# Gated graph layers, relational messages and top-two expert mixing over nodes

A Trainium2 kernel in raw Bass, and a series of changes to it. Each change is traced through the code, then its result is given.

The kernel runs as a sequence of phases: three gated graph layers, a router, routed experts, a relational message phase with a second router, and a final mix of expert results. In each phase every engine has its own instruction stream, and only counted semaphores order one stream against another. In `relational`, tokens go through in groups of four tiles, and each engine runs its list of stages once per step `s`: a stage with delay `d` handles group `s - d`, with `p` alternating between 0 and 1. PE turns rows over and multiplies into PSUM banks such as `RL`, `SC` and `GB`; the scalar engine writes the high halves of split operands and empties some banks; the vector engine writes the low halves, the normalised rows and the scores; GPSIMD takes the inverse roots. On a semaphore that rises once per group, a value of `g + 1` means that group `g` has passed a stage, so a wait for `g` covers the group before.

## The inputs

The reference program's inputs, by name, type and shape:

~~~text
x: float32 [128, 64, 128]
adj: int32 [128, 64, 64]
nodemask: float32 [128, 64]
L0_gnn_weight: float32 [3, 128, 128]
L0_gnn_w_ih: float32 [384, 128]
L0_gnn_w_hh: float32 [384, 128]
L0_gnn_b_ih: float32 [384]
L0_gnn_b_hh: float32 [384]
L0_ffn_Wg: float32 [8, 128]
L0_ffn_bg: float32 [8]
L0_ffn_W1: float32 [8, 512, 128]
L0_ffn_b1: float32 [8, 512]
L0_ffn_W2: float32 [8, 128, 512]
L0_ffn_b2: float32 [8, 128]
L1_gnn_W_fwd: float32 [128, 128]
L1_gnn_W_bwd: float32 [128, 128]
L1_gnn_W_loop: float32 [128, 128]
L1_gnn_Wg_fwd: float32 [128, 128]
L1_gnn_Wg_bwd: float32 [128, 128]
L1_gnn_Wg_loop: float32 [128, 128]
L1_gnn_b_fwd: float32 [39, 128]
L1_gnn_b_bwd: float32 [39, 128]
L1_gnn_b_loop: float32 [1, 128]
L1_gnn_bg_fwd: float32 [39, 128]
L1_gnn_bg_bwd: float32 [39, 128]
L1_gnn_bg_loop: float32 [1, 128]
L1_ffn_Wr: float32 [128, 8]
L1_ffn_br: float32 [8]
L1_ffn_ln_g: float32 [8, 128]
L1_ffn_ln_b: float32 [8, 128]
L1_ffn_W1: float32 [8, 128, 512]
L1_ffn_b1: float32 [8, 512]
L1_ffn_W2: float32 [8, 512, 128]
L1_ffn_b2: float32 [8, 128]
~~~

## The kernel

This version passes the check below. Parts that the changes do not touch are left out, as marked.

~~~python
from contextlib import ExitStack
import concourse.bass as bass
from concourse import mybir
F32 = mybir.dt.float32
F16 = mybir.dt.float16
I32 = mybir.dt.int32
ALU = mybir.AluOpType
ACT = mybir.ActivationFunctionType
AX_X = mybir.AxisListType.X
P = 128
NODES = 64
E = 8
HID = 512
CH = HID // P
LAYERS = 3
GT = 4
GW = GT * P
BLK = 512
RING = 3
RELS = 39
AS = 16.0
WS = 64.0
PS = AS * WS
EPS = 1e-5
BIG = 3.0e38
def flat(ap):
    return ap.rearrange("p a b -> p (a b)")
def wait_from(eng, sem, value):
    if not isinstance(value, int) or value > 0:
        eng.wait_ge(sem, value)
def turns(eng, n, step):
    step(0)
    with eng.Fori(1, n) as i:
        step(i)
def program(nc, ins, out):
    TOK = ins["x"].shape[0] * NODES
    NT = TOK // P
    NG = NT // GT
    NBLK = 2 * TOK // BLK + E - 1
    NBLK += -NBLK % RING
    PAIRS = NG // 2
    x_v = ins["x"].rearrange("(t g) n d -> (g n) t d", g=2)
    out_v = out.rearrange("(t g) n d -> (g n) t d", g=2)
    adj_v = ins["adj"].rearrange("(t g) s n -> (g s) t n", g=2)
    with ExitStack() as ctx:
        def sb(name, shape, dt, c=ctx):
            return c.enter_context(nc.sbuf_tensor(name, shape, dt))
        slots = nc.dram_tensor("slots", [NBLK * BLK, 2 * P], F16).ap()
        results = nc.dram_tensor("results", [NBLK * BLK, P], F32).ap()
        X = sb("X", [P, NT, P], F32)
        ADJ = sb("ADJ", [P, NT, NODES], I32)
        MASK = sb("MASK", [P, NT, P], F16)
        W1 = sb("W1", [P, 2, E * HID], F16)
        W2 = sb("W2", [P, 2, E * CH * P], F16)
        ROWS = sb("ROWS", [P, NT, 2 * P], F16)
        ident = sb("ident", [P, P], F16)
        identf = sb("identf", [P, P], F32)
        before = sb("before", [P, P], F16)
        ones = sb("ones", [P, P], F16)
        ones16 = sb("ones16", [1, P], F16)
        hold = sb("hold", [P, 1], F32)
        mhalf = sb("mhalf", [P, GT], F32)
        revidx = sb("revidx", [P, E], F32)
        WHH = sb("WHH", [P, 2, 3 * P], F16)
        WIH = sb("WIH", [P, LAYERS, 2, 3 * P], F16)
        WREL = sb("WREL", [P, 3, 2, 2 * P], F16)
        WGATE = sb("WGATE", [P, 2, 2, E], F16)
        VT = sb("VT", [P, 96], F32)
# ... lines 69 to 72 left out
        S = sb("S", [P, NT, E], F32)
        prob = sb("prob", [P, 2, NT], F32)
        pos = sb("pos", [P, 2, NT], I32)
        owner = sb("owner", [P, NBLK], I32)
        general = sb("general", [P, 1], I32)
        C_B1A, C_B1B, C_LNG, C_LNB, C_IH, C_HH, C_WG = 0, 32, 64, 72, 80, 83, 86
        NV = C_WG + E
        banks = [ctx.enter_context(nc.psum_tensor(f"bank{i}", [P, 512], F32)) for i in range(8)]
        dma_sems = [ctx.enter_context(nc.semaphore(f"indexed{i}")) for i in range(8)]
# ... lines 82 to 108 left out
def setup(nc, ins, k):
    X, ADJ, MASK, W1, W2, ROWS = k["X"], k["ADJ"], k["MASK"], k["W1"], k["W2"], k["ROWS"]
    banks, VT, NT, NBLK = k["banks"], k["VT"], k["NT"], k["NBLK"]
    ident, identf = k["ident"], k["identf"]
    with ExitStack() as ctx:
        def sb(name, shape, dt):
            return ctx.enter_context(nc.sbuf_tensor(name, shape, dt))
        def sem(name):
            return ctx.enter_context(nc.semaphore(name))
        V = sb("V", [P, P], F32)
        SM = sb("SM", [P, 15, P], F32)
        ST = sb("ST", [P, 12, P], F32)
# ... lines 121 to 129 left out
        STG = sb("STG", [P, E * HID], F32)
        SPL = ROWS[:, :, :].rearrange("p t c -> p (t c)")[:, 0:2 * E * HID].rearrange("p (s n) -> p s n", s=2)
# ... lines 132 to 146 left out
            def small(dst, src):
                sp.dma_start(dst, src).then_inc(loaded, 16)
                nsmall[0] += 16
# ... lines 150 to 177 left out
        NSMALL = nsmall[0]
        @block.gpsimd
        def _(pool):
            pool.memset(zero[:, :], 0.0).then_inc(pchain, 1)
            pool.memset(ident[:, :], 0.0).then_inc(pchain, 1)
            pool.memset(identf[:, :], 0.0).then_inc(pchain, 1)
            pool.memset(k["before"][:, :], 0.0).then_inc(pchain, 1)
# ... lines 185 to 188 left out
            pool.wait_ge(pchain, 4)
            for m in (ident, identf):
                pool.affine_select(out=m[:, :], in_=m[:, :], compare_op=ALU.not_equal, fill=1.0, base=0,
                                   pattern=[[-1, P]], channel_multiplier=1).then_inc(consts, 1)
# ... lines 193 to 218 left out
        def _(pe):
# ... lines 220 to 227 left out
            for l in range(LAYERS):
                pe.matmul(banks[l][:, 0:3 * P], ST[:, 6 + l, :], flat(ST[:, 0:3, :]),
                          start=True, stop=True).then_inc(small_ps, 1)
            pe.wait_ge(small_sb, 7)
            for n in range(3):
                pe.matmul(banks[n][:, 0:P], SM[:, 9 + n, :], ST[:, 9 + n, :], start=True, stop=True)
                pe.transpose(banks[n][:, P:2 * P], SM[:, 9 + n, :], identf[:, :]).then_inc(small_ps, 1)
            for b in range(32):
# ... lines 236 to 239 left out
                for q in range(4):
                    n = (b % 8) * 4 + q
                    last = pe.transpose(banks[4 + b % 4][:, q * 64:(q + 1) * 64].bitcast(F16),
                                        SPL[:, b // 8 % 2, n * P:(n + 1) * P], ident[:, :])
                last.then_inc(t_ps, 1)
        @block.vector
        def _(dve):
            done = [0]
            def link(i):
                done[0] += 1
                i.then_inc(vchain, 1)
                dve.wait_ge(vchain, done[0])
            def split(hi, lo, src, scale):
                link(dve.tensor_scalar(hi, src, scale, None, ALU.mult))
                dve.scalar_tensor_tensor(out=lo, in0=src, scalar=scale, in1=hi, op0=ALU.mult, op1=ALU.subtract)
# ... lines 255 to 259 left out
            split(k["relbias"][:, 0, :], k["relbias"][:, 1, :], rbf[:, :], WS)
            split(k["WGATE"][:, 1, 0, :], k["WGATE"][:, 1, 1, :], wr[:, :], WS)
            dve.tensor_scalar(flat(k["gate_b"][:, :, :]), flat(gbf[:, :, :]), PS, None, ALU.mult)
            dve.wait_ge(small_ps, 1)
# ... lines 264 to 271 left out
            dve.tensor_scalar(k["gru_b"][:, 4:5], k["gru_b"][:, 1:2], -1.0, None, ALU.mult)
            split(k["WGATE"][:, 0, 0, :], k["WGATE"][:, 0, 1, :], VT[:, k["C_WG"]:k["C_WG"] + E], WS)
            split(k["WHH"][:, 0, :], k["WHH"][:, 1, :], flat(ST[:, 3:6, :]), WS)
            for l in range(LAYERS):
# ... lines 276 to 296 left out
def tile_of(buf, t):
    return flat(buf[:, bass.ds(t, 1), :])
def tiles_of(buf, t, n):
    return buf[:, bass.ds(t, n), :]
def passes(pe, out, lhs, rhs, start, stop):
    pe.matmul(out, lhs(0), rhs(0), start=start, stop=False, skip_group_check=True)
    pe.matmul(out, lhs(0), rhs(1), start=False, stop=False, skip_group_check=True)
    return pe.matmul(out, lhs(1), rhs(0), start=False, stop=stop, skip_group_check=True)
def part_norm(dve, k, x_of, st, mv, sems, n):
    stats_done, aggr_done, var_done = sems[0:3]
# ... lines 307 to 317 left out
def root(pool, k, mv, rstd, sems, n):
    pool.wait_ge(sems[2], n)
    pool.tensor_tensor(rstd[:, :], mv[:, :, 1], k["mhalf"][:, :], ALU.pow).then_inc(sems[3], 1)
def finish_norm(dve, x_of, out_of, mv, rstd, sems, n):
    dve.wait_ge(sems[3], n)
    for q in range(GT):
        i = dve.tensor_scalar(out_of(q), x_of(q), mv[:, q, 0:1], rstd[:, q:q + 1], ALU.subtract, ALU.mult)
    i.then_inc(sems[4], 1)
def lo_part(dve, out, src, hi):
    return dve.scalar_tensor_tensor(out=out, in0=src, scalar=AS, in1=hi, op0=ALU.mult, op1=ALU.subtract)
# ... lines 328 to 330 left out
    def step(s, j):
        for d, do in stages:
            if not isinstance(s, int) or 0 <= s - d < n:
                do(s - d, (j - d) % ring)
# ... lines 335 to 342 left out
def first_norm(nc, k):
    X, ROWS, NG = k["X"], k["ROWS"], k["NG"]
    with ExitStack() as ctx:
        def sb(name, shape):
            return [ctx.enter_context(nc.sbuf_tensor(f"n_{name}{p}", shape, F32)) for p in range(2)]
        norm, st, mv, rstd = sb("norm", [P, GT, P]), sb("st", [P, GT, 6]), sb("mv", [P, GT, 2]), sb("rstd", [P, GT])
        lns = [ctx.enter_context(nc.semaphore("n_" + n)) for n in ("stats", "aggr", "var", "rstd", "norm")]
        hi, lo = (ctx.enter_context(nc.semaphore("n_" + n)) for n in ("hi", "lo"))
# ... lines 351 to 353 left out
            def stats(g, p):
                part_norm(dve, k, lambda q: tile_of(X, GT * g + q), st[p], mv[p], lns, g + 1)
            def norms(g, p):
                wait_from(dve, hi, g - 1)
                finish_norm(dve, lambda q: tile_of(X, GT * g + q), lambda q: norm[p][:, q, :], mv[p], rstd[p], lns, g + 1)
            def los(g, p):
                dve.wait_ge(hi, g + 1)
                rows = tiles_of(ROWS, GT * g, GT)
                lo_part(dve, rows[:, :, P:2 * P], norm[p][:, :, :], rows[:, :, 0:P]).then_inc(lo, 1)
            staggered(dve, NG, 2, [(0, stats), (2, los), (1, norms)])
        @block.scalar
        def _(act):
            def his(g, p):
                act.wait_ge(lns[4], g + 1)
                act.activation(tiles_of(ROWS, GT * g, GT)[:, :, 0:P], norm[p][:, :, :], ACT.Copy, scale=AS).then_inc(hi, 1)
            staggered(act, NG, 2, [(0, his)])
        @block.gpsimd
        def _(pool):
            staggered(pool, NG, 2, [(0, lambda g, p: root(pool, k, mv[p], rstd[p], lns, g + 1))])
def gated_graph(nc, k):
    X, MASK, ROWS, WHH, WIH = k["X"], k["MASK"], k["ROWS"], k["WHH"], k["WIH"]
    ident, gru_b, banks, PAIRS = k["ident"], k["gru_b"], k["banks"], k["PAIRS"]
    with ExitStack() as ctx:
        def sb(name, shape, dt):
            return ctx.enter_context(nc.sbuf_tensor(name, shape, dt))
        def sem(name):
            return ctx.enter_context(nc.semaphore("a_" + name))
# ... lines 381 to 383 left out
        H = [sb(f"a_H{p}", [P, GW], F32) for p in two]
        agg = [sb(f"a_agg{p}", [P, 2, GW], F16) for p in two]
        R = [sb(f"a_R{p}", [P, GW], F32) for p in two]
        Z = [sb(f"a_Z{p}", [P, GW], F32) for p in two]
        Y = [sb(f"a_Y{p}", [P, GW], F32) for p in two]
        N = [sb(f"a_N{p}", [P, GW], F32) for p in two]
        T = [sb(f"a_T{p}", [P, GW], F32) for p in two]
# ... lines 391 to 397 left out
        AG, TR = banks[0:2], banks[2:4]
        BR, BZ, BH, BN = banks[4:8]
# ... lines 400 to 403 left out
        def _(pe):
            def h_parts(n, p):
                wait_from(pe, r_sb, n)
                passes(pe, BR[:, :], lambda s: WHH[:, s, 0:P], lambda s: hT[p][:, s, :], True, False)
                wait_from(pe, y_sb, n)
                passes(pe, BZ[:, :], lambda s: WHH[:, s, P:2 * P], lambda s: hT[p][:, s, :], True, False)
                wait_from(pe, t1, n)
                passes(pe, BH[:, :], lambda s: WHH[:, s, 2 * P:], lambda s: hT[p][:, s, :], True, True)
            def agg_parts(n, l, p):
                pe.wait_ge(agg_lo, n + 1)
                passes(pe, BR[:, :], lambda s: WIH[:, l, s, 0:P], lambda s: agg[p][:, s, :], False, True)\
                    .then_inc(r_ps, 1)
                wait_from(pe, t2, n)
# ... lines 417 to 438 left out
            def end(it, p):
                pe.wait_ge(h_lo, 6 * it + 5 + p)
                turn_over(AGh[p], p).then_inc(end_ps, 1)
# ... lines 442 to 480 left out
                    def back(p):
                        act.wait_ge(tok_ps, 4 * it + 2 * (l - 1) + p + 1)
                        act.activation(tok[p][:, :, :, :].rearrange("p s q d -> p (s q d)"), flat(TRh[p]),
                                       ACT.Copy).then_inc(tok_sb, 1)
                    def agg_part(p):
                        act.wait_ge(agg_ps, n + p + 1)
                        act.activation(agg[p][:, 0, :], AG[p][:, :], ACT.Copy).then_inc(agg_hi, 1)
# ... lines 488 to 496 left out
                    def new(p):
                        act.wait_ge(t2, n + p + 1)
                        act.activation(N[p][:, :], T[p][:, :], ACT.Tanh, bias=gru_b[:, 2:3], scale=1 / PS)\
                            .then_inc(n_sb, 1)
                    def hi(p):
                        act.wait_ge(h_new, n + p + 1)
                        act.activation(hT[p][:, 0, :], H[p][:, :], ACT.Copy).then_inc(h_hi, 1)
# ... lines 504 to 528 left out
                    def agg_part(p):
                        dve.wait_ge(agg_hi, n + p + 1)
                        dve.tensor_tensor(agg[p][:, 1, :], AG[p][:, :], agg[p][:, 0, :], ALU.subtract)\
                            .then_inc(agg_lo, 1)
# ... lines 533 to 547 left out
                    def lo(p):
                        dve.wait_ge(h_hi, n + p + 1)
                        dve.tensor_tensor(hT[p][:, 1, :], H[p][:, :], hT[p][:, 0, :], ALU.subtract).then_inc(h_lo, 1)
# ... lines 551 to 580 left out
def router(nc, k):
    X, ROWS, S, WGATE, NG, ident, banks = k["X"], k["ROWS"], k["S"], k["WGATE"], k["NG"], k["ident"], k["banks"]
    with ExitStack() as ctx:
        def sb(name, shape, dt=F32):
            return [ctx.enter_context(nc.sbuf_tensor(f"s_{name}{p}", shape, dt)) for p in range(2)]
        def sem(name):
            return ctx.enter_context(nc.semaphore("s_" + name))
# ... lines 588 to 591 left out
        TB, SC = banks[0:4], banks[4:6]
# ... lines 593 to 595 left out
            def stats(g, p):
                part_norm(dve, k, lambda q: tile_of(X, GT * g + q), st[p], mv[p], lns, g + 1)
            def norms(g, p):
                wait_from(dve, hi, g - 1)
                finish_norm(dve, lambda q: tile_of(X, GT * g + q), lambda q: norm[p][:, q, :], mv[p], rstd[p], lns, g + 1)
            def los(g, p):
                dve.wait_ge(hi, g + 1)
                rows = tiles_of(ROWS, GT * g, GT)
                lo_part(dve, rows[:, :, P:2 * P], norm[p][:, :, :], rows[:, :, 0:P]).then_inc(lo, 1)
            def scores(g, p):
                dve.wait_ge(s_ps, g + 1)
                dve.tensor_tensor(tiles_of(S, GT * g, GT), SC[p][:, 0:GT * E].rearrange("p (q e) -> p q e", e=E),
                                  k["gate_b"][:, 0:1, :].to_broadcast([P, GT, E]), ALU.add).then_inc(score, 1)
# ... lines 609 to 611 left out
            def his(g, p):
                act.wait_ge(lns[4], g + 1)
                act.activation(tiles_of(ROWS, GT * g, GT)[:, :, 0:P], norm[p][:, :, :], ACT.Copy, scale=AS).then_inc(hi, 1)
# ... lines 615 to 640 left out
        def _(pool):
            staggered(pool, NG, 2, [(0, lambda g, p: root(pool, k, mv[p], rstd[p], lns, g + 1))])
def route(nc, k, tag):
    S, prob, pos, owner, revidx, banks = k["S"], k["prob"], k["pos"], k["owner"], k["revidx"], k["banks"]
    NT, NBLK = k["NT"], k["NBLK"]
    with ExitStack() as ctx:
        def sb(name, shape, dt):
            return ctx.enter_context(nc.sbuf_tensor("r" + tag + name, shape, dt))
        def sem(name):
            return ctx.enter_context(nc.semaphore("r" + tag + name))
# ... lines 651 to 666 left out
        MAXB = NT * P // BLK
        block = ctx.enter_context(nc.Block())
        @block.gpsimd
        def _(pool):
            pool.iota(steps[:, :], pattern=[[1, 2 * NBLK]], base=0, channel_multiplier=0,
                      allow_small_or_imprecise_dtypes=True).then_inc(iota_done, 1)
        @block.vector
        def _(dve):
            done = [0]
            def link(i):
                done[0] += 1
                i.then_inc(chain, 1)
                dve.wait_ge(chain, done[0])
# ... lines 680 to 716 left out
            link(dve.tensor_tensor(ends[:, :, :],
                                   steps[:, 0:NBLK].rearrange("p (m o) -> p m o", o=1).to_broadcast([P, NBLK, E]),
                                   nblk[c][:, :].rearrange("p (o e) -> p o e", o=1).to_broadcast([P, NBLK, E]), ALU.is_ge))
            link(dve.tensor_reduce(who_b[:, :], ends[:, :, :], AX_X, ALU.add))
            dve.tensor_scalar(owner[:, :], who_b[:, :], float(E - 1), None, ALU.min)
            link(dve.tensor_tensor(nown[:, :], nblk[c][:, :], nown[:, :], ALU.subtract))
            link(dve.tensor_scalar(nown[:, :], nown[:, :], float(BLK), None, ALU.mult))
            link(dve.tensor_tensor(pre[a][:, :, :], pre[a][:, :, :], counts[:, :, :], ALU.subtract))
            link(dve.tensor_tensor(pre[a][:, :, :], pre[a][:, :, :], by_e(nown[:, :]), ALU.add))
# ... lines 726 to 732 left out
        def _(pe):
            pe.wait_ge(picked, 1)
            pe.matmul(banks[0][:, 0:NT * E], k["before"][:, :], flat(both[:, :, :]), start=True, stop=True)\
                .then_inc(ranked, 1)
            pe.matmul(banks[1][:, 0:NT * E], k["ones"][:, :], flat(both[:, :, :]), start=True, stop=True)\
                .then_inc(ranked, 1)
        @block.scalar
        def _(act):
            act.wait_ge(picked, 2)
            act.activation(prob[:, 0, :], gap[:, :], ACT.Sigmoid, scale=1 / PS)
            act.activation(prob[:, 1, :], gap[:, :], ACT.Sigmoid, scale=-1 / PS)
# ... lines 744 to 754 left out
def experts(nc, k, tag, func, b1_col, m):
    W1, W2, VT, b2rows, owner, banks, ident = (k[n] for n in ("W1", "W2", "VT", "b2rows", "owner", "banks", "ident"))
    NBLK = k["NBLK"]
    x_rows = k["slots"].rearrange("(b p r) c -> p b (r c)", p=P, r=BLK // P)
    y_rows = k["results"].rearrange("(b p r) c -> p b (r c)", p=P, r=BLK // P)
    with ExitStack() as ctx:
        def sb(name, shape, dt):
            return ctx.enter_context(nc.sbuf_tensor("e" + tag + name, shape, dt))
        def sem(name):
            return ctx.enter_context(nc.semaphore("e" + tag + name))
        ring = range(RING)
        xs = [sb(f"xs{j}", [P, GT, 2, P], F16) for j in ring]
        xT = [sb(f"xT{j}", [P, 2, BLK], F16) for j in ring]
        hf = [sb(f"hf{c}", [P, BLK], F32) for c in range(CH)]
        hs = [sb(f"hs{j}", [P, 2, CH, BLK], F16) for j in ring]
        ys = [sb(f"ys{j}", [P, BLK], F32) for j in ring]
        x_loaded = [sem(f"x_loaded{j}") for j in ring]
        y_stored = [sem(f"y_stored{j}") for j in ring]
        xT_ps, xT_sb, h_ps, h_f32, h_hi, h_lo, y_ps, y_sb = (
            sem(n) for n in ("xT_ps", "xT_sb", "h_ps", "h_f32", "h_hi", "h_lo", "y_ps", "y_sb"))
        HB, TB, YB = banks[0:4], banks[4], banks[5:8]
        TBh = TB[:, :].bitcast(F16).rearrange("p (s n) -> p s n", s=2)
        def rounds(eng, step):
            for j in ring:
                step(j, j, 0)
            with eng.Fori(1, NBLK // RING - 1) as i:
                for j in ring:
                    step(RING * i + j, j, i)
            for j in ring:
                step(NBLK - RING + j, j, NBLK // RING - 1)
        last = lambda b: isinstance(b, int) and b == NBLK - 1
        block = ctx.enter_context(nc.Block())
        @block.sync
        def _(sp):
            def load(b, j):
                sp.dma_start(xs[j][:, :, :, :].rearrange("p r s d -> p (r s d)"),
                             flat(x_rows[:, bass.ds(b, 1), :])).then_inc(x_loaded[j], 16)
            for j in ring:
                load(j, j)
            def step(b, j, i):
                if not (isinstance(b, int) and b + RING >= NBLK):
                    sp.wait_ge(xT_ps, b + 1)
                    load(b + RING, j)
# ... lines 798 to 800 left out
            for j in ring:
                sp.wait_ge(y_stored[j], 16 * (NBLK // RING))
        @block.tensor
        def _(pe):
            def turn_over(b, j, i):
                pe.wait_ge(x_loaded[j], 16 * (i + 1))
                wait_from(pe, xT_sb, b)
                for s in range(2):
                    for q in range(GT):
                        t = pe.transpose(TBh[:, s, q * P:(q + 1) * P], xs[j][:, q, s, :], ident[:, :])
                t.then_inc(xT_ps, 1)
            def up(b, j, e):
                pe.wait_ge(xT_sb, b + 1)
                for c in range(CH):
                    wait_from(pe, h_f32, 4 * b + c - 3)
                    passes(pe, HB[c][:, :], lambda s: W1[:, s, bass.ds(e * HID + c * P, P)],
                           lambda s: xT[j][:, s, :], True, True).then_inc(h_ps, 1)
            def down(b, j, e):
                wait_from(pe, y_sb, b - RING + 1)
                for q in range(GT):
                    o = YB[j][:, q * P:(q + 1) * P]
                    for s in range(2):
                        pe.matmul(o, k["ones16"][:, :], b2rows[:, m, s, bass.ds(e * P, P)],
                                  start=(q == 0 and s == 0), stop=False, skip_group_check=True)
                pe.wait_ge(h_lo, 4 * b + 4)
                for q in range(GT):
# ... lines 827 to 831 left out
            def who(b):
                return pe.value_load(owner[0:1, bass.ds(b, 1)], min_val=0, max_val=E - 1)
# ... lines 834 to 836 left out
            def step(b, j, i):
                if not last(b):
                    up(b + 1, (j + 1) % RING, who(b + 1))
                if not (isinstance(b, int) and b >= NBLK - 2):
                    turn_over(b + 2, (j + 2) % RING, i + (j + 2) // RING)
                down(b, j, who(b))
# ... lines 843 to 853 left out
                def hi(c):
                    act.wait_ge(h_f32, 4 * b + c + 1)
                    act.activation(hs[j][:, 0, c, :], hf[c][:, :], ACT.Copy, scale=AS).then_inc(h_hi, 1)
# ... lines 857 to 863 left out
        def _(dve):
            def turned(b, j):
                dve.wait_ge(xT_ps, b + 1)
                wait_from(dve, h_ps, 4 * (b - RING + 1))
                dve.tensor_copy(flat(xT[j][:, :, :]), flat(TBh)).then_inc(xT_sb, 1)
            def lo(b, j, c):
                dve.wait_ge(h_hi, 4 * b + c + 1)
                dve.scalar_tensor_tensor(out=hs[j][:, 1, c, :], in0=hf[c][:, :], scalar=AS, in1=hs[j][:, 0, c, :],
                                         op0=ALU.mult, op1=ALU.subtract).then_inc(h_lo, 1)
# ... lines 873 to 877 left out
            def step(b, j, i):
                for c in range(CH):
                    if c == 2 and not (isinstance(b, int) and b >= NBLK - 2):
                        turned(b + 2, (j + 2) % RING)
                    if not last(b):
# ... lines 883 to 887 left out
def second_weights(nc, ins, k):
    W1, W2, VT, MASK, ADJ, banks, ROWS, NT = (k[n] for n in ("W1", "W2", "VT", "MASK", "ADJ", "banks", "ROWS", "NT"))
    with ExitStack() as ctx:
        def sem(name):
            return ctx.enter_context(nc.semaphore("w_" + name))
        STG = ROWS[:, :, :].rearrange("p t c -> p (t c)")[:, 0:4 * E * HID].bitcast(F32)
        up, down = STG[:, 0:E * HID], STG[:, E * HID:2 * E * HID]
        G = ctx.enter_context(nc.sbuf_tensor("w_gain", [P, E * HID], F32))
        few = ctx.enter_context(nc.sbuf_tensor("w_few", [P, NT * NODES], F16))
        cnt = ctx.enter_context(nc.sbuf_tensor("w_cnt", [P, 1], F32))
        onesf = ctx.enter_context(nc.sbuf_tensor("w_ones", [P, P], F32))
        up_loaded, down_loaded, gained, up_hi, down_hi, b_ps, chain, ones_set, counted, total, b_new = (
            sem(n) for n in ("up_loaded", "down_loaded", "gained", "up_hi", "down_hi", "b_ps", "chain",
                             "ones_set", "counted", "total", "b_new"))
        block = ctx.enter_context(nc.Block())
# ... lines 903 to 909 left out
        def _(pool):
            pool.memset(onesf[:, :], 1.0).then_inc(ones_set, 1)
# ... lines 912 to 918 left out
        def _(dve):
# ... lines 920 to 940 left out
            dve.scalar_tensor_tensor(out=W2[:, 1, :], in0=down, scalar=WS, in1=W2[:, 0, :],
                                     op0=ALU.mult, op1=ALU.subtract)
            dve.wait_ge(b_ps, 1)
            dve.tensor_tensor(VT[:, k["C_B1B"]:k["C_B1B"] + E * CH], VT[:, k["C_B1B"]:k["C_B1B"] + E * CH],
                              banks[0][:, 0:E * CH], ALU.add).then_inc(b_new, 1)
# ... lines 946 to 948 left out
        def _(pe):
            pe.wait_ge(up_loaded, 16)
            for n in range(E * CH):
                i = pe.matmul(banks[0][:, n:n + 1], up[:, n * P:(n + 1) * P],
                              VT[:, k["C_LNB"] + n // CH:k["C_LNB"] + n // CH + 1], start=True, stop=True)
            i.then_inc(b_ps, 1)
            pe.wait_ge(ones_set, 1)
            pe.wait_ge(counted, 1)
            pe.matmul(banks[1][:, 0:1], onesf[:, :], cnt[:, :], start=True, stop=True).then_inc(total, 1)
def mix(dve, k, G, t0, sem_half, sem_full, n):
    for c, done in ((0, sem_half), (1, sem_full)):
# ... lines 960 to 965 left out
def gather(pool, k, t, c, dst, sem):
    pool.indirect_dma_start(out=dst, out_offset=None, in_=k["results"],
                            in_offset=bass.IndirectOffsetOnAxis(ap=k["pos"][:, c, t:t + 1], axis=0)).then_inc(sem, 16)
def relational(nc, ins, k):
    X, MASK, ADJ, ROWS, WREL, WGATE, S = (k[n] for n in ("X", "MASK", "ADJ", "ROWS", "WREL", "WGATE", "S"))
    ident, banks, NG, NT = k["ident"], k["banks"], k["NG"], k["NT"]
    with ExitStack() as ctx:
        def sb(name, shape, dt):
            return ctx.enter_context(nc.sbuf_tensor("c_" + name, shape, dt))
        def sem(name):
            return ctx.enter_context(nc.semaphore("c_" + name))
        two = range(2)
        G = [[sb(f"G{p}{c}", [P, GT, P], F32) for c in two] for p in two]
# ... lines 979 to 989 left out
        AC, AT = sb("AC", [P, GT, P], F16), sb("AT", [P, GT, P], F16)
        HG = sb("HG", [P, GT, 2, 2, P], F32)
        BB = sb("BB", [P, 2, 2, P], F32)
        SUM = sb("SUM", [P, 2, 2, P], F32)
        SIG = sb("SIG", [P, 2, P], F32)
        VG = SIG
        VS = sb("VS", [P, 2, 2, P], F16)
        HOT = sb("HOT", [P, 2, P], F16)
        RV = sb("RV", [P, RELS], F32)
        relrows = nc.dram_tensor("relrows", [RELS, 4 * P], F32).ap()
        gathered = k["dma_sems"][2:4]
        half, full = sem("half"), sem("full")
        ln_a, ln_b, ln_c = ([sem(n + a) for n in ("stats", "aggr", "var", "rstd", "norm")] for a in "abc")
        hi_a, lo_a, a_ps, a_sb, v_ps, sg_sb, val_sb, v_hi, v_lo, rel_ps, rel_sb, x_rel = (
            sem(n) for n in ("hi_a", "lo_a", "a_ps", "a_sb", "v_ps", "sg_sb", "val_sb", "v_hi", "v_lo",
                             "rel_ps", "rel_sb", "x_rel"))
        hi_b, lo_b, b_ps, b_sb, score_ps, score, hi_c, lo_c = (
            sem(n) for n in ("hi_b", "lo_b", "b_ps", "b_sb", "score_ps", "score", "hi_c", "lo_c"))
        (rv_set, rows_packed, g_zero, g_clip, g_ps, g_at, g_hg_ps, g_hg, g_bias, g_sum, g_sig, g_val, g_hi, g_ops,
         g_used) = (sem("g_" + n) for n in ("rv", "packed", "zero", "clip", "ps", "at", "hgps", "hg", "bias", "sum",
                                            "sig", "val", "hi", "ops", "used"))
        V, RL, TA, TBk, SC, GB = banks[0:2], banks[2:4], banks[4], banks[5], banks[6], banks[7]
        halves = lambda b: b[:, :].bitcast(F16).rearrange("p (s n) -> p s n", s=2)
        TAh, TBh = halves(TA), halves(TBk)
        Vv = [b[:, :].rearrange("p (q s d) -> p q s d", q=2, s=2) for b in V]
        GBh = GB[:, 0:256].bitcast(F16)
        xs_of = lambda g: (lambda q: tile_of(X, GT * g + q))
        def if_general(eng):
            n = eng.value_load(k["general"][0:1, 0:1], min_val=0, max_val=NT * P * NODES)
            return eng.If(n > 0)
# ... lines 1020 to 1057 left out
        def _(pe):
            def turn_over(dst, src):
                for s in range(2):
                    for q in range(GT):
                        i = pe.transpose(dst[:, s, q * P:(q + 1) * P], src[:, s, q, :], ident[:, :])
                return i
            def turn_a(g, p):
                pe.wait_ge(lo_a, g + 1)
                turn_over(TAh, tok_a[p]).then_inc(a_ps, 1)
            def values(g, p):
                pe.wait_ge(a_sb, g + 1)
                for q in range(GT):
                    v = q // 2
                    if q % 2 == 0:
                        wait_from(pe, val_sb, 2 * g + v - 1)
                    o = Vv[v][:, q % 2, :, :].rearrange("p s d -> p (s d)")
                    for s in range(2):
                        pe.matmul(o, k["ones16"][:, :], k["relbias"][:, s, :], start=(q % 2 == 0 and s == 0),
                                  stop=False, skip_group_check=True)
                    i = passes(pe, o, lambda s: xT_a[p][:, s, q * P:(q + 1) * P], lambda s: WREL[:, 0, s, :],
                               False, True)
                    if q % 2:
                        i.then_inc(v_ps, 1)
            def neighbours(g, p):
                pe.wait_ge(v_lo, g + 1)
                wait_from(pe, rel_sb, g - 1)
                for q in range(GT):
                    for s in range(2):
                        i = pe.matmul(RL[p][:, q * P:(q + 1) * P], tile_of(MASK, GT * g + q), vs[p][:, s, q, :],
                                      start=(q == 0 and s == 0), stop=True, skip_group_check=True)
                general(g, p)
                pe.matmul(GB[:, 0:E], ident[:, :], WGATE[:, 1, 0, :], start=True, stop=True)\
                    .then_inc(rel_ps, 1)
            def general(g, p):
                with if_general(pe):
                    pe.wait_ge(g_clip, g + 1)
                    for q in range(GT):
                        i = pe.transpose(GBh[:, q * P:(q + 1) * P], AC[:, q, :], ident[:, :])
                    i.then_inc(g_ps, 1)
                    pe.wait_ge(g_at, g + 1)
                    for q in range(GT):
                        wait_from(pe, g_hg, GT * g + q)
                        passes(pe, GB[:, :].rearrange("p (a b) -> p a b", a=2),
                               lambda s: xT_a[p][:, s, q * P:(q + 1) * P],
                               lambda s: WREL[:, 1:3, s, :], True, True).then_inc(g_hg_ps, 1)
                    def rel(r):
                        for q in range(GT):
                            pe.wait_ge(g_ops, (g * RELS + r) * GT + q + 1)
                            for d in two:
                                for s in two:
                                    i = pe.matmul(RL[p][:, q * P:(q + 1) * P], HOT[:, d, :], VS[:, s, d, :],
                                                  start=False, stop=True, skip_group_check=True)
                            i.then_inc(g_used, 1)
                    turns(pe, RELS, rel)
            def turn_b(g, p):
                pe.wait_ge(lo_b, g + 1)
                wait_from(pe, b_sb, g)
                turn_over(TBh, tok_b[p]).then_inc(b_ps, 1)
            def scores(g, p):
                pe.wait_ge(b_sb, g + 1)
                wait_from(pe, score, g)
                for q in range(GT):
                    i = passes(pe, SC[:, q * E:(q + 1) * E], lambda s: xT_b[p][:, s, q * P:(q + 1) * P],
                               lambda s: WGATE[:, 1, s, :], q == 0, True)
                i.then_inc(score_ps, 1)
            staggered(pe, NG, 2, [(0, turn_a), (1, neighbours), (0, values), (2, turn_b), (2, scores)])
        @block.scalar
        def _(act):
            def relu(g, p):
                act.wait_ge(rel_ps, g + 1)
                wait_from(act, x_rel, g)
                act.activation(flat(rl[p][:, :, :]), RL[p][:, :], ACT.Relu, scale=1 / WS).then_inc(rel_sb, 1)
            def sig(g, p):
                for v in two:
                    act.wait_ge(v_ps, 2 * g + v + 1)
                    act.activation(sg[p][:, 2 * v:2 * v + 2, :], Vv[v][:, :, 1, :], ACT.Sigmoid, scale=1 / PS)\
                        .then_inc(sg_sb, 1)
            def his_a(g, p):
                act.wait_ge(ln_a[4], g + 1)
                act.activation(flat(tok_a[p][:, 0, :, :]), flat(norm_a[p][:, :, :]), ACT.Copy, scale=AS)\
                    .then_inc(hi_a, 1)
            def v_his(g, p):
                act.wait_ge(val_sb, 2 * g + 2)
                wait_from(act, rel_ps, g)
                act.activation(flat(vs[p][:, 0, :, :]), flat(val[p][:, :, :]), ACT.Copy).then_inc(v_hi, 1)
            def turned_a(g, p):
                act.wait_ge(a_ps, g + 1)
                act.activation(flat(xT_a[p][:, :, :]), flat(TAh), ACT.Copy).then_inc(a_sb, 1)
            def general(g, p):
                with if_general(act):
                    def rel(r):
                        for q in range(GT):
                            act.wait_ge(g_sum, (g * RELS + r) * GT + q + 1)
                            act.activation(SIG[:, :, :], SUM[:, :, 1, :], ACT.Sigmoid).then_inc(g_sig, 1)
                    turns(act, RELS, rel)
            def his_b(g, p):
                act.wait_ge(ln_b[4], g + 1)
                wait_from(act, b_ps, g)
                act.activation(flat(tok_b[p][:, 0, :, :]), flat(norm_b[p][:, :, :]), ACT.Copy, scale=AS)\
                    .then_inc(hi_b, 1)
            def turned_b(g, p):
                act.wait_ge(b_ps, g + 1)
                wait_from(act, score_ps, g)
                act.activation(flat(xT_b[p][:, :, :]), flat(TBh), ACT.Copy).then_inc(b_sb, 1)
            def his_c(g, p):
                act.wait_ge(ln_c[4], g + 1)
                act.activation(tiles_of(ROWS, GT * g, GT)[:, :, 0:P], norm_c[p][:, :, :], ACT.Copy, scale=AS)\
                    .then_inc(hi_c, 1)
            staggered(act, NG, 2, [(2, relu), (1, sig), (0, his_a), (1, v_his), (0, turned_a), (1, general),
                                   (2, his_b), (2, turned_b), (2, his_c)])
        @block.vector
        def _(dve):
            def mixture(g, p):
                dve.wait_ge(gathered[p], 64 * (g - p) + 128)
                mix(dve, k, G[p], GT * g, half, full, g + 1)
                part_norm(dve, k, xs_of(g), st[0][p], mv[0][p], ln_a, g + 1)
            def values(g, p):
                for v in two:
                    dve.wait_ge(sg_sb, 2 * g + v + 1)
# ... lines 1177 to 1179 left out
            def norms_a(g, p):
                finish_norm(dve, xs_of(g), lambda q: norm_a[p][:, q, :], mv[0][p], rstd[0][p], ln_a, g + 1)
# ... lines 1182 to 1187 left out
            def los_a(g, p):
                dve.wait_ge(hi_a, g + 1)
                lo_part(dve, flat(tok_a[p][:, 1, :, :]), flat(norm_a[p][:, :, :]), flat(tok_a[p][:, 0, :, :]))\
                    .then_inc(lo_a, 1)
            def v_los(g, p):
                dve.wait_ge(v_hi, g + 1)
                dve.tensor_tensor(flat(vs[p][:, 1, :, :]), flat(val[p][:, :, :]), flat(vs[p][:, 0, :, :]),
                                  ALU.subtract).then_inc(v_lo, 1)
            def general(g, p):
                with if_general(dve):
                    wait_from(dve, g_used, g * RELS * GT)
                    dve.memset(AC[:, :, :], 0.0).then_inc(g_zero, 1)
                    dve.wait_ge(g_zero, g + 1)
                    for h in two:
                        part = slice(h * NODES, (h + 1) * NODES)
                        i = dve.tensor_scalar(AC[part, :, part], tiles_of(ADJ, GT * g, GT)[part, :, :], 0, RELS + 2,
                                              ALU.max, ALU.min)
                    i.then_inc(g_clip, 1)
                    dve.wait_ge(g_ps, g + 1)
                    dve.tensor_copy(flat(AT[:, :, :]), GBh).then_inc(g_at, 1)
                    for q in range(GT):
                        dve.wait_ge(g_hg_ps, GT * g + q + 1)
                        dve.tensor_scalar(HG[:, q, :, :, :].rearrange("p a b c -> p (a b c)"), GB[:, :], 1 / PS, None,
                                          ALU.mult).then_inc(g_hg, 1)
                    dve.wait_ge(g_hg, GT * g + GT)
                    dve.wait_ge(rv_set, 1)
                    def rel(r):
                        dve.wait_ge(g_bias, 16 * (g * RELS + r + 1))
                        for q in range(GT):
                            m = (g * RELS + r) * GT + q
                            dve.tensor_tensor(SUM[:, :, :, :].rearrange("p a b c -> p (a b c)"),
                                              HG[:, q, :, :, :].rearrange("p a b c -> p (a b c)"),
                                              BB[:, :, :, :].rearrange("p a b c -> p (a b c)"), ALU.add).then_inc(g_sum, 1)
                            dve.wait_ge(g_sig, m + 1)
                            dve.scalar_tensor_tensor(out=VG[:, :, :], in0=SUM[:, :, 0, :], scalar=WS, in1=SIG[:, :, :],
                                                     op0=ALU.mult, op1=ALU.mult).then_inc(g_val, 1)
                            wait_from(dve, g_used, m)
                            dve.tensor_scalar(HOT[:, 0, :], AT[:, q, :], RV[:, bass.ds(r, 1)], None, ALU.is_equal)
                            dve.tensor_scalar(HOT[:, 1, :], AC[:, q, :], RV[:, bass.ds(r, 1)], None, ALU.is_equal)
                            dve.wait_ge(g_val, m + 1)
                            dve.tensor_copy(VS[:, 0, :, :], VG[:, :, :]).then_inc(g_hi, 1)
                            dve.wait_ge(g_hi, m + 1)
                            dve.tensor_tensor(VS[:, 1, :, :], VG[:, :, :], VS[:, 0, :, :], ALU.subtract)\
                                .then_inc(g_ops, 1)
                    turns(dve, RELS, rel)
            def norms_b(g, p):
                finish_norm(dve, xs_of(g), lambda q: norm_b[p][:, q, :], mv[1][p], rstd[1][p], ln_b, g + 1)
                dve.wait_ge(ln_b[4], g + 1)
                part_norm(dve, k, lambda q: norm_b[p][:, q, :], st[2][p], mv[2][p], ln_c, g + 1)
            def los_b(g, p):
                dve.wait_ge(hi_b, g + 1)
                lo_part(dve, flat(tok_b[p][:, 1, :, :]), flat(norm_b[p][:, :, :]), flat(tok_b[p][:, 0, :, :]))\
                    .then_inc(lo_b, 1)
            def norms_c(g, p):
                wait_from(dve, lo_c, g)
                finish_norm(dve, lambda q: norm_b[p][:, q, :], lambda q: norm_c[p][:, q, :], mv[2][p], rstd[2][p],
                            ln_c, g + 1)
            def los_c(g, p):
                dve.wait_ge(hi_c, g + 1)
                rows = tiles_of(ROWS, GT * g, GT)
                lo_part(dve, rows[:, :, P:2 * P], norm_c[p][:, :, :], rows[:, :, 0:P]).then_inc(lo_c, 1)
            def scores(g, p):
                dve.wait_ge(score_ps, g + 1)
                dve.tensor_tensor(tiles_of(S, GT * g, GT), SC[:, 0:GT * E].rearrange("p (q e) -> p q e", e=E),
                                  k["gate_b"][:, 1:2, :].to_broadcast([P, GT, E]), ALU.add).then_inc(score, 1)
            staggered(dve, NG, 2, [(0, mixture), (1, values), (0, norms_a), (2, sums), (0, los_a), (1, v_los),
                                   (1, general), (2, norms_b), (3, los_c), (2, los_b), (2, norms_c), (3, scores)])
def combine(nc, k):
    NG, X = k["NG"], k["X"]
    RG = 4
    with ExitStack() as ctx:
        def sem(name):
            return ctx.enter_context(nc.semaphore("d_" + name))
        G = [[ctx.enter_context(nc.sbuf_tensor(f"d_G{p}{c}", [P, GT, P], F32)) for c in range(2)] for p in range(RG)]
        gathered = k["dma_sems"][4:4 + RG]
        half, full, stored = sem("half"), sem("full"), sem("stored")
# ... lines 1264 to 1281 left out
        def _(sp):
            def group(g):
                sp.wait_ge(full, g + 1)
                sp.dma_start(k["out_v"][:, bass.ds(GT * g, GT), :], tiles_of(X, GT * g, GT)).then_inc(stored, 16)
            turns(sp, NG, group)
            sp.wait_ge(stored, 16 * NG)
_UNUSED = ("nodemask",)
def kernel(**inputs):
# ... lines 1290 to 1295 left out
    for name in inputs:
# ... lines 1297 to 1300 left out
        args[name] = nc.dram_tensor(f"in_{name}_dram", a.shape, _mybir.dt.from_np(a.dtype), kind="ExternalInput").ap()
    shape = inputs["x"].shape
    out = nc.dram_tensor("out_dram", shape, _mybir.dt.from_np(_np.dtype("float32")), kind="ExternalOutput").ap()
# ... lines 1304 to 1307 left out
~~~

## The check

Each version is built for the chip and then run in the instruction-level simulator with its race detector on. The run must end, and the outputs must be finite and agree with the reference within bounds. A version can fail by a data race (a PSUM bank conflict among them), a semaphore race, a deadlock, NaN or inf, wrong values, a read of memory that it has not written, or a refusal by the build. The simulator fills memory that was never written with NaN and refuses most reads of bytes that still belong to an earlier tile.

## Change 1, to the kernel above

~~~diff
--- before.py
+++ after.py
@@ -1086,7 +1086,7 @@
                         i = pe.matmul(RL[p][:, q * P:(q + 1) * P], tile_of(MASK, GT * g + q), vs[p][:, s, q, :],
                                       start=(q == 0 and s == 0), stop=True, skip_group_check=True)
                 general(g, p)
-                pe.matmul(GB[:, 0:E], ident[:, :], WGATE[:, 1, 0, :], start=True, stop=True)\
+                pe.matmul(SC[:, 256:256 + E], ident[:, :], WGATE[:, 1, 0, :], start=True, stop=True)\
                     .then_inc(rel_ps, 1)
             def general(g, p):
                 with if_general(pe):
~~~

The matmul that ends `neighbours` and increments `rel_ps` now writes `SC[:, 256:256 + E]` instead of `GB[:, 0:E]`, still with `start=True`. Two things are to be checked: whether its clearing of written-bits in `SC` falls outside any accumulation that PE's `scores` still has open, and whether its write is kept apart from the vector engine's `scores` read of the `SC` bank.

PE's `scores` issues twelve matmuls into `SC[:, q * E:(q + 1) * E]`, columns 0 to 31, and clears only at `q == 0`. In PE's list `neighbours` is a separate stage ahead of `scores`, and matmuls complete in program order. The new `start=True` therefore falls between whole groups of `scores`, and it clears bits, not the data in columns 0 to 31. The first place holds.

In step 2 PE runs `scores` for group 0, which brings `score_ps` to 1. In step 3 it runs `neighbours` for group 2. Its waits ask for `v_lo` at 3 and `rel_sb` at 1, and `turn_a` before it for `lo_a` at 4. The vector engine supplies `v_lo` and `lo_a` from `v_los` and `los_a` of its step 3, but its `scores` for group 0 is the last entry there. PE's `wait_from(pe, score, g)` with `g` = 1 comes only after this `neighbours`.

The vector read itself waits for `score_ps` alone, and no printed wait ahead of it in its stream needs this matmul, so it and the new write are unordered in one bank over 128 partitions. The Trainium skill's PSUM page says that disjoint columns still collide: a data race.

Verdict: it fails with a data race.

Result: the version failed with a data race.

~~~text
PsumBankConflict: PSUM bank conflict (core 0): DVE READ(bank6) and the earlier PE WRITE(bank6) both use PSUM bank 6, partitions 0-31, and nothing orders them: the earlier instruction is PE instruction #5368 and engine DVE is only synchronized with PE instructions through #5359. Two engines may not access one 2048-byte PSUM bank within the same 32-partition quadrant at the same time, reads included and whether or not their bytes overlap (here partitions 0-127 on PE and 0-127 on DVE): the bank is one single-ported RAM per partition and the hardware does not arbitrate. On trn2 the NEFF runs to completion and NRT reports TRAINIUM_NC_ERROR_TYPE_PSUM_COLLISION (NRT_EXEC_COMPLETED_WITH_ERR, code 1004), a colliding read can return corrupted data and a colliding Activation or DVE write is mostly dropped; measured for every pairing of a PE write, an Activation read or write and a DVE read or write in one block, clean across quadrants and across banks. Order the two with a semaphore wait, or put them on different banks. (neuron-cc's scheduler fences such pairs, in a pass concourse does not run; Tile serializes the accesses to each PSUM bank.)
[cut]
~~~

## Change 2, to the kernel above

~~~diff
--- before.py
+++ after.py
@@ -1152,7 +1152,6 @@
                     turns(act, RELS, rel)
             def his_b(g, p):
                 act.wait_ge(ln_b[4], g + 1)
-                wait_from(act, b_ps, g)
                 act.activation(flat(tok_b[p][:, 0, :, :]), flat(norm_b[p][:, :, :]), ACT.Copy, scale=AS)\
                     .then_inc(hi_b, 1)
             def turned_b(g, p):
~~~

The change removes the scalar engine's wait on `b_ps` in `his_b`, ahead of its write to the first half of `tok_b[p]`. Two things are to be checked: whether `turn_b` has finished its transposes of the earlier contents of `tok_b[p]` before that write, and whether `los_b` has finished reading the earlier first half by then.

`turn_b` for group `g - 1` reads `tok_b` in eight transposes, and the last increments `b_ps` to `g`. The Trainium skill's TensorE page has these complete in program order, so that count covers all eight. On the scalar engine `turned_b` has delay 2 and opens with `act.wait_ge(b_ps, g + 1)`; for group `g - 1` that asks for `g`, in step `g + 1`. `his_b` for group `g` runs in step `g + 2`, later in the same stream. The stream has therefore already passed `b_ps` at `g`, the value that the deleted line asked for. Group `g - 1` is the nearest earlier user, so this covers `tok_b[p]` whichever parity is reused. For `g` = 0 there is no earlier content, and `wait_from` emits nothing for 0.

`los_b` for group `g - 1` reads `tok_b[p][:, 0, :, :]` and increments `lo_b` to `g`. `turn_b` for that group starts with `pe.wait_ge(lo_b, g + 1)`, which is `g`. So `b_ps` at `g` implies that this read has ended, and `turned_b` carries it to `his_b`. Both places hold.

Verdict: it passes the check.

Result: the version passed the check.

## Change 3, to the kernel above

~~~diff
--- before.py
+++ after.py
@@ -1086,7 +1086,7 @@
                         i = pe.matmul(RL[p][:, q * P:(q + 1) * P], tile_of(MASK, GT * g + q), vs[p][:, s, q, :],
                                       start=(q == 0 and s == 0), stop=True, skip_group_check=True)
                 general(g, p)
-                pe.matmul(GB[:, 0:E], ident[:, :], WGATE[:, 1, 0, :], start=True, stop=True)\
+                pe.matmul(SC[:, 256:256 + E], ident[:, :], WGATE[:, 1, 0, :], start=True, stop=True)\
                     .then_inc(rel_ps, 1)
             def general(g, p):
                 with if_general(pe):
@@ -1239,7 +1239,6 @@
                 lo_part(dve, flat(tok_b[p][:, 1, :, :]), flat(norm_b[p][:, :, :]), flat(tok_b[p][:, 0, :, :]))\
                     .then_inc(lo_b, 1)
             def norms_c(g, p):
-                wait_from(dve, lo_c, g)
                 finish_norm(dve, lambda q: norm_b[p][:, q, :], lambda q: norm_c[p][:, q, :], mv[2][p], rstd[2][p],
                             ln_c, g + 1)
             def los_c(g, p):
~~~

The closing matmul of `neighbours` now writes `SC[:, 256:256 + E]` instead of `GB[:, 0:E]`, and `norms_c` no longer waits on `lo_c`. Two things are to be checked: whether every earlier read of `norm_c[p]` by `his_c` and `los_c` precedes its overwrite in `norms_c`, and whether the matmul is kept apart from the accumulation in `SC` and the vector engine's read of it.

`his_c` and `los_c` both read `norm_c`. `los_c` opens with `dve.wait_ge(hi_c, g + 1)`, so in step 3 the vector stream waits for `his_c` of group 0 before `norms_c` of group 1; that read is ordered. The deleted line asked for `lo_c` at `g`, one group back. In `first_norm`, with two printed `norm` buffers, `norms` waits for `g - 1`; the declaration of `norm_c` is left out, but a count of `g` points to storage that neighbouring groups share.

The vector order in step 3 is `norms_b` for 1, `los_c` for 0, `los_b` for 1, `norms_c` for 1. After `los_c` the stream waits for `hi_b` at 2 and the `ln_c` root at 2. Both are fed by `norms_b` for 1, which was issued before `los_c`. The Trainium skill's VectorE page says that the gap between ops is no data-visibility fence, so the read of group 0 and the overwrite race.

The matmul is a second fault: PE's `neighbours` for group 2 writes `SC` with no wait for the vector `scores` of group 0. That read comes after `norms_c` in step 3, so `norm_c` is met first.

Verdict: it fails with a data race.

Result: the version failed with a data race.

~~~text
RaceCondition: Single-core race (core 0)
WRITE(c_norm_c) without proper synchronization with prior op READ(c_norm_c) which is DVE instruction #1380, but this WRITE is only synchronized with DVE instructions through #1379.
Prior Instruction I-9207 : DVE TensorScalarPtr wait:S[c_hi_c]>=1 out=[dt.float16@ROWS_set+128:[[16384, 128], [256, 4], [1, 128]]] in=[dt.float32@c_norm_c_set:[[512, 128], [1, 512]], 16, dt.float16@ROWS_set:[[16384, 128], [256, 4], [1, 128]]] op0=AluOpType.mult reverse0=False op1=AluOpType.subtract reverse1=False apply_transpose=False is_tensor_scalar_addr=False is_scalar_tensor_tensor=True is_tensor_tensor_scan=False negate_second_output=False  update:S[c_lo_c]++1
[cut]
~~~

## Change 4, to the kernel above

~~~diff
--- before.py
+++ after.py
@@ -1138,7 +1138,6 @@
                     .then_inc(hi_a, 1)
             def v_his(g, p):
                 act.wait_ge(val_sb, 2 * g + 2)
-                wait_from(act, rel_ps, g)
                 act.activation(flat(vs[p][:, 0, :, :]), flat(val[p][:, :, :]), ACT.Copy).then_inc(v_hi, 1)
             def turned_a(g, p):
                 act.wait_ge(a_ps, g + 1)
~~~

The change removes the scalar engine's wait on `rel_ps` in `v_his`, ahead of its write to the first half of `vs[p]`. Two things are to be checked: whether the matmuls of `neighbours` have finished reading the earlier contents of `vs[p]` before that write, and whether the `v_los` write of the second half, released by `v_hi`, also follows those reads.

`neighbours` for group `g - 1` reads both halves of `vs[p]` in eight matmuls, and its closing matmul then increments `rel_ps` to `g`. Matmuls complete in program order, so that count covers all eight reads. In the scalar engine's list `relu` has delay 2 and comes first; `v_his` has delay 1. In step `g + 1`, `relu` handles group `g - 1` and its `act.wait_ge(rel_ps, g + 1)` asks for `g`. `v_his` for group `g` follows in the same step of the same stream, so its write already stands behind `rel_ps` at `g`. At `g` = 0 nothing was read earlier, and the deleted line emitted no wait.

`v_los` for group `g` opens with `dve.wait_ge(v_hi, g + 1)`. `v_hi` gains one per `v_his`, so the value `g + 1` needs the scalar write just placed. The vector write of the second half therefore follows the same eight reads.

`v_los` for group `g - 1` also reads the first half. `neighbours` for that group begins with `pe.wait_ge(v_lo, g + 1)`, here `g`, so `rel_ps` at `g` covers that read too. Every reuse of `vs` stays ordered.

Verdict: it passes the check.

Result: the version passed the check.
